# A change to a kernel

A Trainium2 kernel in raw Bass. Each change is traced through the code before it is run; then its result is given, and at the end why.

## The inputs

From the reference program:

~~~python
kernel_name = 'mk_prb_d1_jaxref_r4_3da668'
~~~

The reference program's inputs, by name, type and shape:

~~~text
L0_attn_x: float32 [4, 1024, 256]
L0_attn_gamma: float32 [256]
L0_attn_W_qkv: float32 [256, 3072]
L0_attn_W_gates: float32 [256, 16]
L0_attn_b_gates: float32 [16]
L0_attn_W_out: float32 [1024, 256]
L0_ffn_wqkv: float32 [2, 256, 1536]
L0_ffn_q_scale: float32 [2, 64]
L0_ffn_k_scale: float32 [2, 64]
L0_ffn_wo: float32 [2, 512, 256]
L0_ffn_ln_g: float32 [2, 256]
L0_ffn_ln_b: float32 [2, 256]
L0_ffn_w1: float32 [2, 256, 1364]
L0_ffn_b1: float32 [2, 1364]
L0_ffn_w2: float32 [2, 682, 256]
L0_ffn_b2: float32 [2, 256]
~~~

## The kernel

This version passes the check below. Parts that the changes do not touch are left out, as marked.

~~~python
from contextlib import ExitStack
import numpy as np
from concourse import mybir
F32 = mybir.dt.float32
F32R = mybir.dt.float32r
ALU = mybir.AluOpType
ACT = mybir.ActivationFunctionType
AXIS = mybir.AxisListType
P = 128
D = 256
CT = D // P
DH = 64
SEQ = 1024
BATCH = 4
TILES = 4
CHUNK = TILES * P
HALVES = SEQ // CHUNK
CHUNKS = BATCH * HALVES
PAIRS = 4
GROUP = 2 * PAIRS
GC = GROUP * DH
UNITS = 2 * PAIRS
HI, LO = 0, 1
PASSES = ((HI, HI), (HI, LO), (LO, HI))
MASKED = -1e30
VALUE, ZERO, VALUE_2 = range(3)
A_HEADS, A_WINDOW = 16, 64
A_GROUPS = A_HEADS // GROUP
A_INNER = A_HEADS * DH
def numbered(steps, sizes):
    first, n = {}, 0
    for step in steps:
        if step[0] in sizes:
# ... lines 34 to 36 left out
class Count:
    def __init__(self, sem, before, steps, sizes, unit=1, credit=0):
        self.sem, self.unit, self.credit = sem, unit, credit
        self.first0, self.before = numbered(before, sizes)
        self.first, self.each = numbered(steps, sizes)
    def number(self, it, step, i=0):
        return (self.first0 if it is None else self.first)[step] + i
    def past(self, it, step, i=0):
        return self.upto(it, self.number(it, step, i))
    def upto(self, it, n):
        if it is None:
            return self.credit + self.unit * (n + 1)
        return it * (self.unit * self.each) + (self.credit + self.unit * (self.before + n + 1))
def fill_steps(steps, sizes):
    return [(step, i) for step in steps if step[0] in sizes for i in range(sizes[step[0]])]
def key_tiles(half):
    for kt in range(-1 if half else 0, TILES):
# ... lines 54 to 73 stand in the diff
        minus_half = sb("minus_half", [P, TILES])
        x_tok = sb("x_tok", [P, TILES, D])
        xT = sb("xT", [P, 2, CT, CHUNK], F32R)
        q = sb("q", [P, A_GROUPS, PAIRS, CHUNK])
        o = sb("o", [P, A_GROUPS, 2, PAIRS, CHUNK], F32R)
        kT = sb("kT", [P, PAIRS, A_WINDOW + CHUNK])
# ... lines 80 to 87 stand in the diff
        mean_var = sb("mean_var", [P, TILES, 2])
        rstd = sb("rstd", [P, TILES])
        sumsq = sb("sumsq", [P, TILES])
# ... lines 91 to 144 stand in the diff
        hi_taken = count("hi_taken", highs)
        emptied = count("emptied", {kind: n for kind, n in fills.items() if kind not in wholes})
        copied = count("copied", wholes, credit=1)
        fills_before, fills_in = fill_steps(before, fills), fill_steps(steps, fills)
        def vacated(it, n):
            step, i = (fills_before if it is None else fills_in)[n]
            taken = copied if step[0] in wholes else emptied
            return taken.sem, taken.past(it, step, i)
# ... lines 153 to 159 stand in the diff
        o_emptied = count("o_emptied", {"values": 1}, credit=1)
        x_loaded = count("x_loaded", {"load_x": 1}, unit=16)
        bn_done = count("bn_done", {"norm_stats": 1})
        aggregated = count("aggregated", {"norm_stats": 1})
# ... lines 164 to 176 left out
        keys_back = count("keys_back", {"keys_back": 1}, unit=16, credit=1)
        y_loaded = count("y_loaded", {"load_y": 1}, unit=16)
        y_stored = count("y_stored", {"load_y": 1}, unit=16, credit=1)
        consts_loaded = nc.alloc_semaphore("a_consts_loaded")
# ... lines 181 to 187 stand in the diff
        zeroed = nc.alloc_semaphore("a_zeroed")
        CONSTS = 4
        pieces = []
# ... lines 191 to 201 left out
                return stages[i % 3][:, 0:shape[1]]
            return stages[i % 3][:, 0:shape[1] * shape[2]].rearrange("p (c n) -> p c n", n=shape[2])
        def prepared(it, h):
# ... lines 205 to 212 stand in the diff
            col = (2 * pair + head) * DH
            return values_of(half, group, tile)[:, col:col + DH]
        def like(source, place):
            if len(place.shape) == 2:
                return source[:]
            return source[:].rearrange("p (a b d) -> p a b d", a=place.shape[1], b=place.shape[2])
        block = ctx.enter_context(nc.Block())
# ... lines 220 to 226 stand in the diff
                sp.sem_inc(each.sem, 1)
            def load_x(it, h):
                if it is not None:
                    sp.wait_ge(filled.sem, filled.past(it, ("transpose_x", h - 1), CT - 1) if h else filled.upto(it, -1))
                sequence, half = prepared(it, h)
                sp.dma_start(x_tok[:], tokens_of(x, sequence, half)).then_inc(x_loaded.sem, 16)
            def store_normed(it, h):
                sp.wait_ge(x_normed.sem, x_normed.past(it, ("norm_apply", h)))
                sequence, half = prepared(it, h)
                sp.dma_start(tokens_of(normed, sequence, half, ahead=1), x_tok[:]).then_inc(normed_stored.sem, 16)
# ... lines 237 to 247 left out
            with sp.Fori(0, BATCH) as it:
                for step in steps:
# ... lines 250 to 254 left out
                    elif kind == "load_y":
                        sp.wait_ge(y_stored.sem, y_stored.upto(it, a - 1))
                        sp.sem_inc(sp_carried, 1)
                        sp.dma_start(y_tok[:], tokens_of(x, it, a)).then_inc(y_loaded.sem, 16)
                    elif kind == "keep_keys":
                        sp.wait_ge(copied.sem, copied.past(it, ("project_qk", a), 1) if a >= PAIRS else copied.upto(it, -1))
                        sp.sem_inc(sp_carried, 1)
                        sp.wait_ge(keys_kept.sem, keys_kept.upto(it, keys_kept.number(it, step) - 1))
# ... lines 263 to 274 stand in the diff
        @block.gpsimd
        def _(pool):
# ... lines 277 to 282 stand in the diff
            def rms_power(it, h):
                pool.wait_ge(ms_ready.sem, ms_ready.past(it, ("rms_scale", h)))
                nc.gpsimd.tensor_tensor(rms[:], rms[:], minus_half[:], ALU.pow).then_inc(rms_ready.sem, 1)
# ... lines 286 to 294 stand in the diff
                        power(it, a)
# ... lines 296 to 312 stand in the diff
        def _(pe):
            def take_bank(it, n):
                if n >= 3:
                    pe.wait_ge(*vacated(it, n - 3))
                elif it is not None:
                    pe.wait_ge(emptied.sem, emptied.upto(it, -1))
                    pe.wait_ge(copied.sem, copied.upto(it, -1))
                return bank[n % 3]
            def products(out, lhs, rhs, tiles):
                order = [(c, a, b) for c in range(tiles) for a, b in PASSES]
                for i, (c, a, b) in enumerate(order):
                    last = nc.tensor.matmul(out, lhs(c, a), rhs(c, b), start=(i == 0), stop=(i == len(order) - 1))
                return last
            def transpose_x(it, h):
                pe.wait_ge(x_ready.sem, x_ready.past(it, ("rms_apply", h)))
# ... lines 328 to 332 left out
            def gates(it, h):
# ... lines 334 to 339 left out
            def project_qk(it, a):
                k, pair = divmod(a, PAIRS)
                _, group = half_group(k)
                if k % A_GROUPS == 0 and pair == 0:
                    pe.wait_ge(emptied.sem, emptied.past(it, ("transpose_x", k // A_GROUPS - 1), CT - 1))
                for which in (0, 1):
                    out = take_bank(it, filled.number(it, ("project_qk", a), which))
                    col = which * A_INNER + (group * PAIRS + pair) * P
                    products(out[:], lambda c, part: wqkv[:, part, c, col:col + P], lambda c, part: xT[:, part, c, :],
                             CT).then_inc(filled.sem, 1)
            pe.wait_ge(consts_loaded, 16 * CONSTS)
            transpose_x(None, HALVES - 1)
            pe.wait_ge(stage_emptied, 5)
# ... lines 353 to 355 left out
            pe.wait_ge(stage_emptied, len(pieces))
            pe.wait_ge(zeroed, 1)
            with pe.Fori(0, BATCH) as it:
                for kind, a in steps:
# ... lines 360 to 413 stand in the diff
                        gates(it, a)
        def high_targets(it, kind, a):
            assert kind == "transpose_x"
            return [(lambda part, c=c: xT[:, part, c, :]) for c in range(CT)]
        def whole_targets(kind, a):
            if kind == "project_qk":
                k, pair = divmod(a, PAIRS)
# ... lines 421 to 430 stand in the diff
            act.sem_inc(copied.sem, 1)
            def take_high(it, kind, a):
                for i, place in enumerate(high_targets(it, kind, a)):
                    n = filled.number(it, (kind, a), i)
                    act.wait_ge(filled.sem, filled.upto(it, n))
                    nc.scalar.activation(place(HI), like(bank[n % 3], place(HI)), ACT.Copy).then_inc(hi_taken.sem, 1)
            def take_whole(it, kind, a):
                for i, place in enumerate(whole_targets(kind, a)):
# ... lines 439 to 444 stand in the diff
                    if it is not None or t:
                        act.wait_ge(squared.sem, squared.upto(it, squared.number(it, ("rms_sum", h), t) - 1))
                    nc.scalar.activation(square[:], x_tok[:, t, :], ACT.Square, accum_out=sumsq[:, t:t + 1]).then_inc(squared.sem, 1)
            def gates(it, h):
                act.wait_ge(gate_biased.sem, gate_biased.past(it, ("gates", h)))
                nc.scalar.activation(gate_in[:], gate_in[:], ACT.Exp, scale=-1.0).then_inc(gate_exped.sem, 1)
            for kind, a in before:
                if kind == "split":
                    act.wait_ge(staged[a % 3], 16 * (a // 3 + 1))
                    nc.scalar.activation(pieces[a][1], stage_of(a), ACT.Copy).then_inc(stage_hi_taken, 1)
# ... lines 455 to 462 left out
            with act.Fori(0, BATCH) as it:
                for kind, a in steps:
                    if kind == "project_qk" and PAIRS <= a < PAIRS * (A_GROUPS + 1):
# ... lines 466 to 478 stand in the diff
                    elif kind == "values":
                        _, group = half_group(a // PAIRS)
                        act.wait_ge(o_filled.sem, o_filled.past(it, (kind, a)))
                        nc.scalar.activation(o[:, group, HI, a % PAIRS, :], o_bank[:], ACT.Copy).then_inc(o_hi_taken.sem, 1)
# ... lines 483 to 487 left out
        def _(dve):
# ... lines 489 to 494 left out
            def norm_stats(it, h):
                dve.wait_ge(x_loaded.sem, x_loaded.past(it, ("load_x", h)))
# ... lines 497 to 499 left out
                dve.wait_ge(bn_done.sem, bn_done.past(it, ("norm_stats", h)))
# ... lines 501 to 504 left out
                dve.wait_ge(aggregated.sem, aggregated.past(it, ("norm_stats", h)))
                nc.vector.tensor_scalar(rstd[:], mean_var[:, :, 1], 1e-5, None, ALU.add).then_inc(var_ready.sem, 1)
            def norm_apply(it, h):
                dve.wait_ge(rstd_ready.sem, rstd_ready.past(it, ("norm_stats", h)))
# ... lines 509 to 512 left out
                dve.wait_ge(squared.sem, squared.past(it, ("rms_sum", h), TILES - 1))
                nc.vector.tensor_scalar(rms[:], sumsq[:], 1e-24, 1.0 / D, ALU.max, ALU.mult).then_inc(ms_ready.sem, 1)
            def rms_apply(it, h):
                dve.wait_ge(rms_ready.sem, rms_ready.past(it, ("rms_scale", h)))
                dve.wait_ge(normed_stored.sem, normed_stored.past(it, ("norm_apply", h)))
# ... lines 518 to 527 left out
                dve.wait_ge(gate_exped.sem, gate_exped.past(it, ("gates", h)))
                nc.vector.tensor_scalar(gate_in[:], gate_in[:], 1.0, None, ALU.add).then_inc(gate_plus_1.sem, 1)
                dve.wait_ge(gate_plus_1.sem, gate_plus_1.past(it, ("gates", h)))
# ... lines 531 to 533 left out
            for kind, a in before:
                if kind == "split":
                    _, hi, lo = pieces[a]
                    dve.wait_ge(stage_hi_taken, a + 1)
                    nc.vector.tensor_tensor(lo, stage_of(a), hi.bitcast(F32), ALU.subtract).then_inc(stage_emptied, 1)
                elif kind == "rms_apply":
                    dve.wait_ge(consts_loaded, 16 * CONSTS)
# ... lines 541 to 543 left out
                elif kind in highs:
                    take_low(None, kind, a)
# ... lines 546 to 580 stand in the diff
                        norm_apply(it, a)
                    elif kind == "rms_scale":
                        rms_scale(it, a)
# ... lines 584 to 587 left out
F_HEADS, F_WINDOW, F_DEPTH = 8, 128, 2
F_INNER = F_HEADS * DH
HID = D * 4 * 2 // 3
FH = 6
HT = -(-HID // FH)
# ... lines 593 to 596 left out
def ffn_phase(nc, layer, state_in, state_out, ahead_out, attended, wqkv_in, q_scale, k_scale, wo_in, ln_g, ln_b, w1_in, b1, w2_in, b2,
              masks, identity, tables_in):
    with ExitStack() as ctx:
        def sb(name, shape, dt=F32):
            return ctx.enter_context(nc.sbuf_tensor(f"f{layer}_{name}", shape, dt))
        NU = HALVES * UNITS
        wqkv = sb("wqkv", [P, 2, CT, 3 * F_INNER], F32R)
# ... lines 604 to 611 left out
        ident = sb("ident", [P, P])
        mask = sb("mask", [P, 2, 2 * P])
# ... lines 614 to 620 left out
        kT = sb("kT", [P, PAIRS, P + CHUNK])
        v = sb("v", [P, TILES, F_INNER])
        v_kept = sb("v_kept", [P, F_INNER])
        probT = sb("probT", [P, 2, 2 * TILES * P])
        u = sb("u", [P, 4, 2, CHUNK], F32R)
        prob = sb("prob", [P, 2, 2, 2, 2 * P])
# ... lines 627 to 635 left out
        neg_max = sb("neg_max", [P, 2, 2, 2])
        row_sum = sb("row_sum", [P, 2, 2, 2])
        row_inv = sb("row_inv", [P, 2, 2, 2])
        halves = prob[:].rearrange("p a b c d -> p (a b c d)").rearrange("p (s n) -> p s n", s=2)
        stages = [halves[:, 0], halves[:, 1], x1[:].rearrange("p t d -> p (t d)")]
        scores = [[ctx.enter_context(nc.psum_tensor(f"f{layer}_scores{i}{h}", [P, 2, 2 * P], F32)) for h in (0, 1)] for i in (0, 1)]
        bank = [ctx.enter_context(nc.psum_tensor(f"f{layer}_bank{i}", [P, 512], F32)) for i in range(3)]
        o_bank = ctx.enter_context(nc.psum_tensor(f"f{layer}_o_bank", [P, CHUNK], F32))
        y_banks = scores[1]
        steps = []
# ... lines 646 to 674 left out
        before = [("load_x", e), ("load_tables", e), ("split", 0), ("transpose_x", e), ("split", 1), ("split", 2), ("split", 3),
                  ("scale_tables", e), ("project_qk", t0), ("project_qk", t0 + 1), ("rope", t0), ("split", 4), ("project_qk", t0 + 2),
                  ("rope_sum", t0), ("rope", t0 + 1), ("split", 5), ("project_qk", t0 + 3), ("rope_sum", t0 + 1), ("rope", t0 + 2),
                  ("split", 6), ("transpose_qk", t0), ("project_v", e), ("rope_sum", t0 + 2), ("rope", t0 + 3), ("split", 7),
                  ("transpose_qk", t0 + 1), ("rope_sum", t0 + 3), ("split", 8), ("transpose_qk", t0 + 2), ("split", 9),
                  ("transpose_qk", t0 + 3), ("split", 10), ("split", 11)]
        def sem(name):
            return nc.alloc_semaphore(f"f{layer}_{name}")
        def count(name, sizes, unit=1, credit=0):
            return Count(sem(name), before, steps, sizes, unit, credit)
        fills = {"project_qk": 2, "project_v": TILES, "project_o": TILES, "transpose": 2, "transpose_x": CT, "transpose_h": CT,
                 "transpose_qk": 2, "up": 2}
        wholes = {kind: fills[kind] for kind in ("project_v", "transpose", "transpose_qk")}
        highs = {kind: n for kind, n in fills.items() if kind not in ("project_qk", "project_o", "up", *wholes)}
        filled = count("filled", fills)
        hi_taken = count("hi_taken", highs)
        emptied = count("emptied", {kind: n for kind, n in fills.items() if kind not in wholes})
        copied = count("copied", wholes, credit=1)
# ... lines 693 to 697 left out
        scored = count("scored", {"scores": 1})
        negated = count("negated", {"scores": 2})
        exped = count("exped", {"scores": 2}, credit=1)
        inverted = count("inverted", {"weigh": 1})
# ... lines 702 to 704 left out
        o_emptied = count("o_emptied", {"values": 1}, credit=1)
# ... lines 706 to 736 left out
        consts_loaded = sem("consts_loaded")
        staged = [sem(f"staged{i}") for i in range(3)]
        stage_hi_taken = sem("stage_hi_taken")
        stage_emptied = sem("stage_emptied")
        dve_carried, sp_carried, pool_carried = sem("dve_carried"), sem("sp_carried"), sem("pool_carried")
        zeroed = sem("zeroed")
        pieces = []
# ... lines 744 to 762 left out
        def values_of(half, tile):
            return v_kept[:] if tile < 0 or (half == 0 and tile == TILES - 1) else v[:, tile]
        def value_operand(half, tile, pair, head):
            col = (2 * pair + head) * DH
            return values_of(half, tile)[:, col:col + DH]
# ... lines 768 to 845 left out
                        sp.wait_ge(scored.sem, scored.past(it, ("scores", (a + 1) * UNITS - 1)))
# ... lines 847 to 882 left out
                pool.wait_ge(clamped.sem, clamped.past(it, ("project_qk", a)))
# ... lines 884 to 931 left out
            def take_bank(it, n):
                if n >= 3:
                    pe.wait_ge(*vacated(it, n - 3))
                elif it is not None:
                    pe.wait_ge(emptied.sem, emptied.upto(it, -1))
                    pe.wait_ge(copied.sem, copied.upto(it, -1))
                return bank[n % 3]
            def products(out, lhs, rhs, tiles):
                order = [(c, a, b) for c in range(tiles) for a, b in PASSES]
                for i, (c, a, b) in enumerate(order):
                    last = nc.tensor.matmul(out, lhs(c, a), rhs(c, b), start=(i == 0), stop=(i == len(order) - 1))
                return last
# ... lines 944 to 951 left out
                    pe.wait_ge(x_loaded.sem, x_loaded.past(it, ("load_x", a)))
# ... lines 953 to 992 left out
                        pe.wait_ge(exped.sem, exped.past(it, ("scores", a - 2), 1) if a >= 2 else exped.upto(it, -1))
# ... lines 994 to 1003 left out
                            pe.wait_ge(normalized.sem, normalized.past(it, ("weigh", a), head))
# ... lines 1005 to 1020 left out
                        pe.wait_ge(o_emptied.sem, o_emptied.past(it, ("values", PAIRS * (a + 1) - 1)))
# ... lines 1022 to 1041 left out
                            pe.wait_ge(exped.sem, exped.past(it, ("scores", (a // FH + 1) * UNITS - 1), 1))
# ... lines 1043 to 1072 left out
                        act.wait_ge(emptied.sem, emptied.past(it, ("project_qk", a - 1), which))
# ... lines 1074 to 1098 left out
                            act.wait_ge(negated.sem, negated.past(it, ("scores", a), head))
# ... lines 1100 to 1129 left out
                    dve.wait_ge(raw_taken.sem, raw_taken.past(it, ("project_qk", a), which))
                    nc.vector.tensor_reduce(norm[:, a % TILES, which, :], square[:, which, :].rearrange("p (h d) -> p h d", d=DH), AXIS.X,
                                            ALU.add).then_inc(emptied.sem, 1)
                dve.wait_ge(emptied.sem, emptied.past(it, ("project_qk", a), KEY))
# ... lines 1134 to 1145 left out
                dve.wait_ge(norm_ready.sem, norm_ready.past(it, ("project_qk", a)))
# ... lines 1147 to 1180 left out
                        dve.wait_ge(exped.sem, exped.past(it, ("scores", a), 1))
# ... lines 1182 to 1244 left out
def local_attention_program(nc, x, gamma, w_qkv, w_gates, b_gates, w_out, wqkv, q_scale, k_scale, wo, ln_g, ln_b, w1, b1, w2, b2,
# ... lines 1246 to 1248 left out
    attended = nc.dram_tensor("attended", [BATCH, SEQ, D], F32).ap()
# ... lines 1250 to 1253 left out
def window_masks(window):
    query, key = np.arange(P)[:, None], np.arange(2 * P)[None]
    distance = P + query - key
# ... lines 1257 to 1262 stand in the diff
    inv_freq = f(1) / f(10000) ** (half_idx / f(DH))
    t = np.arange(SEQ, dtype=f)
    freqs = t[:, None] * inv_freq[None, :]
    base = (half_idx + f(0.4 * DH)) / f(1.4 * DH)
    scale = base[None, :] ** ((t - SEQ // 2) / f(F_WINDOW // 2))[:, None]
    freqs, scale = (np.concatenate([a, a], axis=-1) for a in (freqs, scale))
# ... lines 1269 to 1272 left out
def kernel(L0_attn_x, L0_attn_gamma, L0_attn_W_qkv, L0_attn_W_gates, L0_attn_b_gates, L0_attn_W_out, L0_ffn_wqkv, L0_ffn_q_scale,
           L0_ffn_k_scale, L0_ffn_wo, L0_ffn_ln_g, L0_ffn_ln_b, L0_ffn_w1, L0_ffn_b1, L0_ffn_w2, L0_ffn_b2):
    import concourse.bacc as bacc
    from concourse.bass_utils import run_bass_kernel_spmd
    arrays = {
# ... lines 1278 to 1284 stand in the diff
    args = [nc.dram_tensor(name, a.shape, mybir.dt.from_np(a.dtype), kind="ExternalInput").ap() for name, a in arrays.items()]
    out = nc.dram_tensor("out", (BATCH, SEQ, D), F32, kind="ExternalOutput").ap()
    local_attention_program(nc, *args, out)
    return run_bass_kernel_spmd(nc, [arrays], core_ids=[0]).results[0]["out"]
~~~

## The check

Each version is built for the chip and then run in the instruction-level simulator with its race detector on. The run must end, and the outputs must be finite and agree with the reference within bounds. A version can fail by a data race, a semaphore race, a deadlock, NaN or inf, wrong values, a read of memory that it has not written, or a refusal by the build. The simulator fills memory that was never written with NaN and refuses most reads of bytes that still belong to an earlier tile.

## Change 1, to the kernel above

~~~diff
--- before.py
+++ after.py
@@ -54,20 +54,42 @@
         yield kt, max(2 * kt + 1, 0) * P, min(2 * kt + 3, 2 * TILES) * P, max(kt, 0) * P, min(kt + 2, TILES) * P
 def tokens_of(state, sequence, half, ahead=0):
     return state[sequence, ahead + half * CHUNK:ahead + (half + 1) * CHUNK, :].rearrange("(t p) d -> p t d", p=P)
+A_ORDER = [("scores", 0), ("softmax", 0), ("weigh", 0), ("keep_keys", 0), ("scores", 1), ("transpose", 0), ("softmax", 1), ("weigh", 1),
+           ("keep_keys", 1), ("project_v", 0), ("project_v", 1), ("project_v", 2), ("project_v", 3), ("load_x", 0), ("scores", 2), ("values", 0),
+           ("transpose", 1), ("softmax", 2), ("weigh", 2), ("keep_keys", 2), ("norm_stats", 0), ("norm_apply", 0), ("scores", 3), ("load_y", 0),
+           ("project_qk", 4), ("values", 1), ("transpose", 2), ("softmax", 3), ("weigh", 3), ("keep_keys", 3), ("rms_sum", 0), ("rms_scale", 0),
+           ("scores", 4), ("project_qk", 5), ("values", 2), ("transpose", 3), ("softmax", 4), ("weigh", 4), ("keep_keys", 4), ("keys_back", 8),
+           ("rms_apply", 0), ("scores", 5), ("project_qk", 6), ("values", 3), ("transpose", 4), ("softmax", 5), ("weigh", 5), ("keep_keys", 5),
+           ("keys_back", 9), ("project_v", 4), ("project_v", 5), ("project_v", 6), ("project_v", 7), ("scores", 6), ("values", 4),
+           ("project_qk", 7), ("project_out", 0), ("project_out", 1), ("project_out", 2), ("project_out", 3), ("transpose", 5), ("softmax", 6),
+           ("weigh", 6), ("keep_keys", 6), ("keys_back", 10), ("transpose_x", 0), ("gates", 0), ("scores", 7), ("project_qk", 8), ("values", 5),
+           ("transpose", 6), ("softmax", 7), ("weigh", 7), ("keep_keys", 7), ("keys_back", 11), ("scores", 8), ("project_qk", 9), ("values", 6),
+           ("transpose", 7), ("softmax", 8), ("weigh", 8), ("keys_back", 12), ("scores", 9), ("project_qk", 10), ("values", 7), ("transpose", 8),
+           ("softmax", 9), ("weigh", 9), ("keys_back", 13), ("project_v", 8), ("project_v", 9), ("project_v", 10), ("project_v", 11),
+           ("load_x", 1), ("scores", 10), ("values", 8), ("project_qk", 11), ("project_out", 4), ("project_out", 5), ("project_out", 6),
+           ("project_out", 7), ("transpose", 9), ("softmax", 10), ("weigh", 10), ("keys_back", 14), ("norm_stats", 1), ("norm_apply", 1),
+           ("scores", 11), ("load_y", 1), ("project_qk", 12), ("values", 9), ("transpose", 10), ("softmax", 11), ("weigh", 11),
+           ("keys_back", 15), ("rms_sum", 1), ("rms_scale", 1), ("scores", 12), ("project_qk", 13), ("values", 10), ("transpose", 11),
+           ("softmax", 12), ("weigh", 12), ("rms_apply", 1), ("scores", 13), ("project_qk", 14), ("values", 11), ("transpose", 12),
+           ("softmax", 13), ("weigh", 13), ("project_v", 12), ("project_v", 13), ("project_v", 14), ("project_v", 15), ("scores", 14),
+           ("values", 12), ("project_qk", 15), ("project_out", 8), ("project_out", 9), ("project_out", 10), ("project_out", 11),
+           ("transpose", 13), ("softmax", 14), ("weigh", 14), ("transpose_x", 1), ("gates", 1), ("scores", 15), ("project_qk", 16),
+           ("values", 13), ("transpose", 14), ("softmax", 15), ("weigh", 15), ("project_qk", 17), ("values", 14), ("transpose", 15),
+           ("project_qk", 18), ("values", 15), ("project_qk", 19), ("project_out", 12), ("project_out", 13), ("project_out", 14),
+           ("project_out", 15)]
 def attention_phase(nc, x, gamma, w_qkv, w_gates, b_gates, w_out, masks, identity, normed, hidden, attended):
     with ExitStack() as ctx:
         def sb(name, shape, dt=F32):
             return ctx.enter_context(nc.sbuf_tensor("a_" + name, shape, dt))
         BLOCKS = HALVES * A_GROUPS
-        NU = BLOCKS * UNITS
-        NP = BLOCKS * PAIRS
-        K0 = P - A_WINDOW
-        KEYS = A_WINDOW + P
+        BLOCK = A_WINDOW
+        SLOT = 3 * BLOCK
+        PROBS = TILES * SLOT + BLOCK
         wqkv = sb("wqkv", [P, 2, CT, 3 * A_INNER], F32R)
         wout = sb("wout", [P, 2, A_INNER // P, D], F32R)
         wgate = sb("wgate", [P, 2, CT, A_HEADS], F32R)
         ident = sb("ident", [P, P])
-        mask = sb("mask", [P, 2, KEYS])
+        mask = sb("mask", [P, 2, P])
         gamma_row = sb("gamma_row", [P, D])
         bgate_row = sb("bgate_row", [P, A_HEADS])
         zero_rows = sb("zero_rows", [BATCH, D])
@@ -80,8 +102,8 @@
         k_kept = sb("k_kept", [P, A_GROUPS, PAIRS, A_WINDOW])
         v = sb("v", [P, TILES, GC])
         v_kept = sb("v_kept", [P, A_GROUPS, GC])
-        probT = sb("probT", [P, 2, 2 * TILES * P])
-        prob = sb("prob", [P, 2, 2, 2, 2 * P])
+        probT = sb("probT", [P, 2, 2, PROBS])
+        prob = sb("prob", [P, 2, 2, TILES, P])
         y_tok = sb("y_tok", [P, TILES, D])
         square = sb("square", [P, D], mybir.dt.bfloat16)
         bn = sb("bn", [P, TILES, 6])
@@ -91,54 +113,22 @@
         rms = sb("rms", [P, TILES])
         gate_in = sb("gate_in", [P, TILES, A_HEADS])
         gate = sb("gate", [P, HALVES, TILES, A_HEADS])
-        neg_max = sb("neg_max", [P, 2, 2, 2])
-        row_sum = sb("row_sum", [P, 2, 2, 2])
-        row_inv = sb("row_inv", [P, 2, 2, 2])
+        neg_max = sb("neg_max", [P, 2, 2, TILES])
+        row_sum = sb("row_sum", [P, 2, 2, TILES])
+        row_inv = sb("row_inv", [P, 2, 2, TILES])
         halves = prob[:].rearrange("p a b c d -> p (a b c d)").rearrange("p (s n) -> p s n", s=2)
         stages = [halves[:, 0], halves[:, 1], y_tok[:].rearrange("p t d -> p (t d)")]
-        scores = [[ctx.enter_context(nc.psum_tensor(f"a_scores{i}{h}", [P, 2, 2 * P], F32)) for h in (0, 1)] for i in (0, 1)]
+        scores = [[ctx.enter_context(nc.psum_tensor(f"a_scores{i}{h}", [P, TILES, P], F32)) for h in (0, 1)] for i in (0, 1)]
         bank = [ctx.enter_context(nc.psum_tensor(f"a_bank{i}", [P, 512], F32)) for i in range(3)]
         o_bank = ctx.enter_context(nc.psum_tensor("a_o_bank", [P, CHUNK], F32))
-        prepare = {2: "load_x", 4: "norm_stats", 5: "norm_apply", 6: "rms_sum", 7: "rms_scale", 9: "rms_apply",
-                   12: "transpose_x", 13: "gates"}
-        steps = []
-        for s in range(NU + 3):
-            k, r = divmod(s, UNITS)
-            if s < NU:
-                steps.append(("scores", s))
-            if s % (2 * UNITS) == 6 and s < NU:
-                steps.append(("load_y", s // (2 * UNITS)))
-            if r == 6:
-                steps.append(("project_qk", PAIRS * (k + 1)))
-            elif r in (0, 2) and k >= 1:
-                steps.append(("project_qk", PAIRS * k + 1 + r // 2))
-            if r == 4 and k >= 1:
-                steps.append(("project_out", k - 1))
-            if s >= 4 and s % 2 == 0:
-                steps.append(("values", (s - 4) // 2))
-            if r == 4 and k >= 1:
-                steps.append(("project_qk", PAIRS * k + 3))
-            if 2 <= s < NU + 2:
-                steps.append(("transpose", s - 2))
-            if s < NU:
-                steps += [("softmax", s), ("weigh", s)]
-            if r % 2 == 1 and k < A_GROUPS:
-                steps.append(("keep_keys", s // 2))
-            if r % 2 == 1 and A_GROUPS - 1 <= k < BLOCKS - 1:
-                steps.append(("keys_back", PAIRS * (k + 1) + r // 2))
-            if r == 2 and k < BLOCKS:
-                steps.append(("project_v", k))
-            for h in range(HALVES):
-                if s - 2 * UNITS * h in prepare:
-                    steps.append((prepare[s - 2 * UNITS * h], h))
-        steps += [("project_qk", PAIRS * BLOCKS + 3), ("project_out", BLOCKS - 1)]
+        steps = list(A_ORDER)
         e, a0 = HALVES - 1, PAIRS * BLOCKS
         before = [("load_x", e), ("norm_stats", e), ("norm_apply", e), ("rms_sum", e), ("rms_scale", e), ("split", 0), ("rms_apply", e),
                   ("split", 1), ("transpose_x", e), ("split", 2), ("split", 3), ("split", 4), ("gates", e), ("project_qk", a0), ("split", 5),
                   ("project_qk", a0 + 1), ("split", 6), ("project_qk", a0 + 2), ("split", 7), ("project_qk", a0 + 3), ("split", 8)]
         def count(name, sizes, unit=1, credit=0):
             return Count(nc.alloc_semaphore("a_" + name), before, steps, sizes, unit, credit)
-        fills = {"project_qk": 2, "project_v": TILES, "project_out": TILES, "transpose": 2, "transpose_x": CT, "gates": 1}
+        fills = {"project_qk": 2, "project_v": 1, "project_out": 1, "transpose": 2, "transpose_x": CT, "gates": 1}
         wholes = {kind: fills[kind] for kind in ("project_qk", "project_v", "transpose")}
         highs = {kind: n for kind, n in fills.items() if kind not in ("project_out", "gates", *wholes)}
         filled = count("filled", fills)
@@ -153,7 +143,7 @@
         scored = count("scored", {"scores": 1})
         negated = count("negated", {"scores": 2})
         exped = count("exped", {"scores": 2}, credit=1)
-        inverted = count("inverted", {"weigh": 1})
+        inverted = count("inverted", {"weigh": 2})
         normalized = count("normalized", {"weigh": 2})
         o_filled = count("o_filled", {"values": 1})
         o_hi_taken = count("o_hi_taken", {"values": 1})
@@ -181,7 +171,7 @@
         staged = [nc.alloc_semaphore(f"a_staged{i}") for i in range(3)]
         stage_hi_taken = nc.alloc_semaphore("a_stage_hi_taken")
         stage_emptied = nc.alloc_semaphore("a_stage_emptied")
-        dve_carried, sp_carried, pool_carried = (nc.alloc_semaphore(f"a_{name}_carried") for name in ("dve", "sp", "pool"))
+        dve_carried, sp_carried, pool_carried, pe_carried = (nc.alloc_semaphore(f"a_{name}_carried") for name in ("dve", "sp", "pool", "pe"))
         zero_rows_ready = nc.alloc_semaphore("a_zero_rows_ready")
         zero_rows_stored = nc.alloc_semaphore("a_zero_rows_stored")
         exponent_ready = nc.alloc_semaphore("a_exponent_ready")
@@ -205,8 +195,12 @@
             return 0 if it is None else (it + (h + 1) // HALVES) % BATCH, (h + 1) % HALVES
         def half_group(k):
             return (k // A_GROUPS) % HALVES, k % A_GROUPS
-        def unit_place(u):
-            return u // UNITS, u % UNITS // 2, 2 * (u % 2)
+        def blocks_of(row):
+            return row.rearrange("p (t s c) -> p t s c", t=TILES, c=BLOCK)
+        def lower_probs(head, turn):
+            return blocks_of(probT[0:BLOCK, turn, head, BLOCK:PROBS])[:, :, 0:2, :]
+        def upper_probs(head, turn):
+            return blocks_of(probT[BLOCK:P, turn, head, 0:PROBS - BLOCK])[:, :, 0:3:2, :]
         def values_of(half, group, tile):
             return v_kept[:, group] if tile < 0 or (half == 0 and tile == TILES - 1) else v[:, tile]
         def value_operand(half, group, tile, pair, head):
@@ -220,7 +214,7 @@
         @block.sync
         def _(sp):
             sp.dma_start(ident[:], identity).then_inc(consts_loaded, 16)
-            sp.dma_start(mask[:], masks.rearrange("s p k -> p s k")[:, :, K0:2 * P]).then_inc(consts_loaded, 16)
+            sp.dma_start(mask[:], masks.rearrange("s p k -> p s k")).then_inc(consts_loaded, 16)
             sp.dma_start(gamma_row[:], gamma.unsqueeze(0).broadcast_to([P, D])).then_inc(consts_loaded, 16)
             sp.dma_start(bgate_row[:], b_gates.unsqueeze(0).broadcast_to([P, A_HEADS])).then_inc(consts_loaded, 16)
             for each in (y_stored, keys_kept, keys_back):
@@ -263,12 +257,12 @@
                         sp.dma_start(k_kept[:, a // PAIRS, a % PAIRS, :], kT[:, a % PAIRS, CHUNK:CHUNK + A_WINDOW]).then_inc(keys_kept.sem, 16)
                     elif kind == "keys_back":
                         k, pair = divmod(a, PAIRS)
-                        sp.wait_ge(scored.sem, scored.past(it, ("scores", UNITS * (k - 1) + 2 * pair + 1)))
+                        sp.wait_ge(scored.sem, scored.past(it, ("scores", PAIRS * (k - 1) + pair)))
                         sp.wait_ge(keys_back.sem, keys_back.upto(it, keys_back.number(it, step) - 1))
                         sp.dma_start(kT[:, pair, 0:A_WINDOW], k_kept[:, k % A_GROUPS, pair, :]).then_inc(keys_back.sem, 16)
-                    elif kind == "project_out" and a % A_GROUPS == A_GROUPS - 1:
-                        sp.wait_ge(emptied.sem, emptied.past(it, step, TILES - 1))
-                        sp.dma_start(tokens_of(attended, it, a // A_GROUPS), y_tok[:]).then_inc(y_stored.sem, 16)
+                    elif kind == "project_out" and a // TILES % A_GROUPS == A_GROUPS - 1 and a % TILES == TILES - 1:
+                        sp.wait_ge(emptied.sem, emptied.past(it, step))
+                        sp.dma_start(tokens_of(attended, it, a // (A_GROUPS * TILES)), y_tok[:]).then_inc(y_stored.sem, 16)
             sp.wait_ge(y_stored.sem, y_stored.upto(BATCH, -1))
             sp.wait_ge(normed_stored.sem, normed_stored.upto(BATCH, -1))
             sp.wait_ge(zero_rows_stored, 16 * 2)
@@ -277,6 +271,8 @@
             pool.memset(zero_rows[:], 0.0).then_inc(zero_rows_ready, 1)
             pool.memset(minus_half[:], -0.5).then_inc(exponent_ready, 1)
             pool.memset(kT[:, :, 0:A_WINDOW], 0.0)
+            pool.memset(v_kept[:], 0.0)
+            pool.memset(probT[:], 0.0).then_inc(zeroed, 1)
             def power(it, h):
                 pool.wait_ge(var_ready.sem, var_ready.past(it, ("norm_stats", h)))
                 nc.gpsimd.tensor_tensor(rstd[:], rstd[:], minus_half[:], ALU.pow).then_inc(rstd_ready.sem, 1)
@@ -286,9 +282,6 @@
             pool.wait_ge(exponent_ready, 1)
             power(None, HALVES - 1)
             rms_power(None, HALVES - 1)
-            pool.wait_ge(stage_emptied, len(pieces))
-            pool.memset(prob[:, :, :, :, 0:K0], 0.0).then_inc(zeroed, 1)
-            pool.wait_ge(zeroed, 1)
             with pool.Fori(0, BATCH) as it:
                 for kind, a in steps:
                     if kind == "norm_stats":
@@ -296,17 +289,17 @@
                     elif kind == "rms_scale":
                         rms_power(it, a)
                     elif kind == "weigh":
-                        k, pair, tile = unit_place(a)
+                        k, pair = divmod(a, PAIRS)
                         half, group = half_group(k)
-                        if a % (2 * UNITS) == 0:
+                        if a % (A_GROUPS * PAIRS) == 0:
                             pool.wait_ge(gated.sem, gated.upto(it, half - 1))
-                        pool.wait_ge(inverted.sem, inverted.past(it, (kind, a)))
-                        pool.sem_inc(pool_carried, 1)
                         for head in (0, 1):
                             h = group * GROUP + 2 * pair + head
-                            for t in (0, 1):
-                                part = prob[:, a % 2, head, t, K0:2 * P]
-                                last = nc.gpsimd.tensor_scalar(part, part, row_inv[:, a % 2, head, t:t + 1], gate[:, half, tile + t, h:h + 1],
+                            pool.wait_ge(inverted.sem, inverted.past(it, (kind, a), head))
+                            pool.sem_inc(pool_carried, 1)
+                            for t in range(TILES):
+                                part = prob[:, a % 2, head, t, :]
+                                last = nc.gpsimd.tensor_scalar(part, part, row_inv[:, a % 2, head, t:t + 1], gate[:, half, t, h:h + 1],
                                                                ALU.mult, ALU.mult)
                             last.then_inc(normalized.sem, 1)
         @block.tensor
@@ -360,54 +353,59 @@
                     if kind == "project_qk":
                         project_qk(it, a)
                     elif kind == "scores":
-                        k, pair, tile = unit_place(a)
+                        k, pair = divmod(a, PAIRS)
                         half, group = half_group(k)
-                        if tile == 0:
-                            pe.wait_ge(copied.sem, copied.past(it, ("project_qk", PAIRS * k + pair), 1) if k else copied.upto(it, -1))
-                            if half:
-                                pe.wait_ge(keys_back.sem, keys_back.past(it, ("keys_back", PAIRS * k + pair)))
+                        pe.wait_ge(copied.sem, copied.past(it, ("project_qk", PAIRS * k + pair), 1) if k else copied.upto(it, -1))
+                        if half:
+                            pe.wait_ge(keys_back.sem, keys_back.past(it, ("keys_back", PAIRS * k + pair)))
                         pe.wait_ge(exped.sem, exped.past(it, ("scores", a - 2), 1) if a >= 2 else exped.upto(it, -1))
-                        for t in (0, 1):
-                            col = (tile + t) * P
-                            for head in (0, 1):
-                                rows = slice(DH * head, DH * (head + 1))
-                                mm = nc.tensor.matmul(scores[a % 2][head][:, t, K0:2 * P], q[rows, group, pair, col:col + P],
-                                                      kT[rows, pair, col:col + KEYS], start=True, stop=True)
+                        pe.sem_inc(pe_carried, 1)
+                        for t in range(TILES):
+                            for b in (0, 1):
+                                col = t * P + b * BLOCK
+                                for head in (0, 1):
+                                    rows = slice(DH * head, DH * (head + 1))
+                                    keys = kT[rows, pair, col:col + P].rearrange("p (s c) -> p s c", c=BLOCK)
+                                    out = scores[a % 2][head][b * BLOCK:(b + 1) * BLOCK, t, :].rearrange("p (s c) -> p s c", c=BLOCK)
+                                    mm = nc.tensor.matmul(out, q[rows, group, pair, col:col + BLOCK], keys if b else keys[:, ::-1, :],
+                                                          start=True, stop=True)
                         mm.then_inc(scored.sem, 1)
                     elif kind == "transpose":
                         for head in (0, 1):
                             out = take_bank(it, filled.number(it, (kind, a), head))
                             pe.wait_ge(normalized.sem, normalized.past(it, ("weigh", a), head))
-                            for j in range(4):
-                                last = nc.tensor.transpose(out[:, j * P:(j + 1) * P], prob[:, a % 2, head, j // 2, (j % 2) * P:(j % 2 + 1) * P],
-                                                           ident[:])
+                            for t in range(TILES):
+                                last = nc.tensor.transpose(out[:, t * P:(t + 1) * P], prob[:, a % 2, head, t, :], ident[:])
                             last.then_inc(filled.sem, 1)
                     elif kind == "values":
                         k, pair = divmod(a, PAIRS)
                         half, group = half_group(k)
-                        pe.wait_ge(copied.sem, copied.past(it, ("transpose", 2 * a + 1), 1))
+                        pe.wait_ge(copied.sem, copied.past(it, ("transpose", a), 1))
                         pe.wait_ge(o_emptied.sem, o_emptied.upto(it, a - 1))
-                        order = list(key_tiles(half))
-                        for i, (tile, p0, p1, o0, o1) in enumerate(order):
+                        order = [(t, BLOCK + t * SLOT, t * P, min(SLOT, CHUNK - t * P)) for t in range(TILES)]
+                        if half:
+                            order = [(-1, 0, 0, BLOCK)] + order
+                        for i, (tile, p0, o0, n) in enumerate(order):
                             for head in (0, 1):
-                                mm = nc.tensor.matmul(o_bank[DH * head:DH * (head + 1), o0:o1], value_operand(half, group, tile, pair, head),
-                                                      probT[:, head, p0:p1], start=(i == 0), stop=(i == len(order) - 1),
+                                mm = nc.tensor.matmul(o_bank[DH * head:DH * (head + 1), o0:o0 + n], value_operand(half, group, tile, pair, head),
+                                                      probT[:, a % 2, head, p0:p0 + n], start=(i == 0), stop=(i == len(order) - 1),
                                                       skip_group_check=True)
                         mm.then_inc(o_filled.sem, 1)
                     elif kind == "project_v":
-                        _, group = half_group(a)
-                        for t in range(TILES):
-                            out = take_bank(it, filled.number(it, (kind, a), t))
-                            col = 2 * A_INNER + group * GC
-                            products(out[:], lambda c, part: xT[:, part, c, t * P:(t + 1) * P], lambda c, part: wqkv[:, part, c, col:col + GC],
-                                     CT).then_inc(filled.sem, 1)
+                        k, t = divmod(a, TILES)
+                        _, group = half_group(k)
+                        out = take_bank(it, filled.number(it, (kind, a)))
+                        col = 2 * A_INNER + group * GC
+                        products(out[:], lambda c, part: xT[:, part, c, t * P:(t + 1) * P], lambda c, part: wqkv[:, part, c, col:col + GC],
+                                 CT).then_inc(filled.sem, 1)
                     elif kind == "project_out":
-                        _, group = half_group(a)
-                        pe.wait_ge(o_emptied.sem, o_emptied.past(it, ("values", PAIRS * (a + 1) - 1)))
-                        for t in range(TILES):
-                            out = take_bank(it, filled.number(it, (kind, a), t))
-                            products(out[:, 0:D], lambda c, part: o[:, group, part, c, t * P:(t + 1) * P],
-                                     lambda c, part: wout[:, part, group * PAIRS + c, :], PAIRS).then_inc(filled.sem, 1)
+                        k, t = divmod(a, TILES)
+                        _, group = half_group(k)
+                        if t == 0:
+                            pe.wait_ge(o_emptied.sem, o_emptied.past(it, ("values", PAIRS * (k + 1) - 1)))
+                        out = take_bank(it, filled.number(it, (kind, a)))
+                        products(out[:, 0:D], lambda c, part: o[:, group, part, c, t * P:(t + 1) * P],
+                                 lambda c, part: wout[:, part, group * PAIRS + c, :], PAIRS).then_inc(filled.sem, 1)
                     elif kind == "transpose_x":
                         transpose_x(it, a)
                     elif kind == "gates":
@@ -421,10 +419,8 @@
                 _, group = half_group(k)
                 return [q[:, group, pair, :], kT[:, pair, A_WINDOW:A_WINDOW + CHUNK]]
             if kind == "project_v":
-                half, group = half_group(a)
-                return [values_of(half, group, t) for t in range(TILES)]
-            assert kind == "transpose"
-            return [probT[:, head, a % 2 * 4 * P:(a % 2 + 1) * 4 * P] for head in (0, 1)]
+                k, t = divmod(a, TILES)
+                return [values_of(*half_group(k), t)]
         @block.scalar
         def _(act):
             act.sem_inc(exped.sem, 1)
@@ -439,6 +435,12 @@
                     n = filled.number(it, (kind, a), i)
                     act.wait_ge(filled.sem, filled.upto(it, n))
                     nc.scalar.activation(place, bank[n % 3][:], ACT.Copy).then_inc(copied.sem, 1)
+            def take_probs(it, a):
+                for head in (0, 1):
+                    n = filled.number(it, ("transpose", a), head)
+                    act.wait_ge(filled.sem, filled.upto(it, n))
+                    nc.scalar.activation(lower_probs(head, a % 2), blocks_of(bank[n % 3][0:BLOCK]), ACT.Copy)
+                    nc.scalar.activation(upper_probs(head, a % 2), blocks_of(bank[n % 3][BLOCK:P]), ACT.Copy).then_inc(copied.sem, 1)
             def rms_sum(it, h):
                 act.wait_ge(x_normed.sem, x_normed.past(it, ("norm_apply", h)))
                 for t in range(TILES):
@@ -466,13 +468,15 @@
                         act.wait_ge(keys_kept.sem, keys_kept.past(it, ("keep_keys", a - PAIRS)))
                     if kind in highs:
                         take_high(it, kind, a)
+                    elif kind == "transpose":
+                        take_probs(it, a)
                     elif kind in wholes:
                         take_whole(it, kind, a)
                     elif kind == "softmax":
                         for head in (0, 1):
                             act.wait_ge(negated.sem, negated.past(it, ("scores", a), head))
-                            for t in (0, 1):
-                                e = nc.scalar.activation(prob[:, a % 2, head, t, K0:2 * P], scores[a % 2][head][:, t, K0:2 * P], ACT.Exp,
+                            for t in range(TILES):
+                                e = nc.scalar.activation(prob[:, a % 2, head, t, :], scores[a % 2][head][:, t, :], ACT.Exp,
                                                          bias=neg_max[:, a % 2, head, t:t + 1], scale=-1.0,
                                                          accum_out=row_sum[:, a % 2, head, t:t + 1])
                             e.then_inc(exped.sem, 1)
@@ -546,35 +550,35 @@
             with dve.Fori(0, BATCH) as it:
                 for kind, a in steps:
                     if kind == "scores":
-                        k, _, tile = unit_place(a)
-                        half, _ = half_group(k)
+                        half, _ = half_group(a // PAIRS)
                         dve.wait_ge(scored.sem, scored.past(it, (kind, a)))
                         dve.sem_inc(dve_carried, 1)
                         for head in (0, 1):
-                            for t in (0, 1):
-                                s = scores[a % 2][head][:, t, K0:2 * P]
-                                m = nc.vector.tensor_tensor_reduce(out=s, in0=s, in1=mask[:, min(half * TILES + tile + t, 1)], scale=-DH ** -0.5,
+                            for t in range(TILES):
+                                s = scores[a % 2][head][:, t, :]
+                                m = nc.vector.tensor_tensor_reduce(out=s, in0=s, in1=mask[:, min(half * TILES + t, 1)], scale=-DH ** -0.5,
                                                                    scalar=3e38, op0=ALU.add, op1=ALU.min,
                                                                    accum_out=neg_max[:, a % 2, head, t:t + 1])
                             m.then_inc(negated.sem, 1)
                     elif kind in highs:
                         take_low(it, kind, a)
                     elif kind == "weigh":
-                        dve.wait_ge(exped.sem, exped.past(it, ("scores", a), 1))
-                        nc.vector.reciprocal(row_inv[:, a % 2], row_sum[:, a % 2]).then_inc(inverted.sem, 1)
+                        for head in (0, 1):
+                            dve.wait_ge(exped.sem, exped.past(it, ("scores", a), head))
+                            nc.vector.reciprocal(row_inv[:, a % 2, head], row_sum[:, a % 2, head]).then_inc(inverted.sem, 1)
                     elif kind == "values":
                         _, group = half_group(a // PAIRS)
                         dve.wait_ge(o_hi_taken.sem, o_hi_taken.past(it, (kind, a)))
                         nc.vector.tensor_tensor(o[:, group, LO, a % PAIRS, :], o_bank[:], o[:, group, HI, a % PAIRS, :].bitcast(F32),
                                                 ALU.subtract).then_inc(o_emptied.sem, 1)
                     elif kind == "project_out":
-                        half, group = half_group(a)
-                        if group == 0:
+                        k, t = divmod(a, TILES)
+                        half, group = half_group(k)
+                        if group == 0 and t == 0:
                             dve.wait_ge(y_loaded.sem, y_loaded.past(it, ("load_y", half)))
-                        for t in range(TILES):
-                            n = filled.number(it, (kind, a), t)
-                            dve.wait_ge(filled.sem, filled.upto(it, n))
-                            nc.vector.tensor_tensor(y_tok[:, t, :], bank[n % 3][:, 0:D], y_tok[:, t, :], ALU.add).then_inc(emptied.sem, 1)
+                        n = filled.number(it, (kind, a))
+                        dve.wait_ge(filled.sem, filled.upto(it, n))
+                        nc.vector.tensor_tensor(y_tok[:, t, :], bank[n % 3][:, 0:D], y_tok[:, t, :], ALU.add).then_inc(emptied.sem, 1)
                     elif kind == "norm_stats":
                         norm_stats(it, a)
                     elif kind == "norm_apply":
@@ -1257,6 +1261,13 @@
     other = np.where((distance >= 0) & (distance <= window), 0.0, MASKED)
     first = np.where(key < P, MASKED, other)
     return np.stack([first, other]).astype(np.float32)
+def block_masks():
+    query, key = np.arange(P)[:, None], np.arange(P)[None]
+    place = np.where(query < A_WINDOW, (key + A_WINDOW) % P, key)
+    distance = A_WINDOW + query % A_WINDOW - place
+    other = np.where((distance >= 0) & (distance <= A_WINDOW), 0.0, MASKED)
+    first = np.where((query < A_WINDOW) & (place < A_WINDOW), MASKED, other)
+    return np.stack([first, other]).astype(np.float32)
 def rotary_tables():
     f = np.float32
     half_idx = np.arange(0, DH, 2, dtype=f)
@@ -1278,7 +1289,7 @@
         "x": L0_attn_x, "gamma": L0_attn_gamma, "w_qkv": L0_attn_W_qkv, "w_gates": L0_attn_W_gates, "b_gates": L0_attn_b_gates,
         "w_out": L0_attn_W_out, "wqkv": L0_ffn_wqkv, "q_scale": L0_ffn_q_scale, "k_scale": L0_ffn_k_scale, "wo": L0_ffn_wo,
         "ln_g": L0_ffn_ln_g, "ln_b": L0_ffn_ln_b, "w1": L0_ffn_w1, "b1": L0_ffn_b1, "w2": L0_ffn_w2, "b2": L0_ffn_b2,
-        "gated_masks": window_masks(A_WINDOW), "layer_masks": window_masks(F_WINDOW), "identity": np.eye(P, dtype=np.float32),
+        "gated_masks": block_masks(), "layer_masks": window_masks(F_WINDOW), "identity": np.eye(P, dtype=np.float32),
         "tables": rotary_tables()}
     arrays = {f"in_{name}": np.ascontiguousarray(a) for name, a in arrays.items()}
     nc = bacc.Bacc("TRN2", target_bir_lowering=False, num_devices=1)
~~~

### Trace

1. The hunks, in order.
- `A_ORDER` is a literal step list. `NU`, `NP`, `K0`, `KEYS` go; `BLOCK`=64, `SLOT`=192, `PROBS`=832 come; mask becomes [P,2,128].
- `probT` is [P,2,2,832] and `prob` [P,2,2,4,128]; the statistics tiles widen to 4; a scores bank holds [P,4,128]; the generated order is removed.
- `project_v` and `project_out` fill one bank per step; `inverted` counts 2 per weigh; `pe_carried` is new.
- `lower_probs`, `upper_probs`, the mask load, and the SP indices for `keys_back` and the store of `attended`.
- Pool: memsets of `v_kept` and `probT` replace that of `prob`, with its two waits; weigh goes per head.
- PE: scores in 64-query blocks, transposes, values, `project_v`, `project_out`.
- ACT: `take_probs`, softmax. DVE: scores, weigh, `project_out`. Host: `block_masks`.

2. Space. `probT` goes from 8192 to 13312 B per partition, mask from 1536 to 1024, the three statistics tiles gain 96 B in all, and `prob` stays at 8192: a net 4704 B. The large tiles: wqkv 49152, wout 16384, q 16384, o 32768, xT 8192, kT 9216, k_kept 2048, v 8192, v_kept 4096, probT 13312, prob 8192, x_tok and y_tok 8192, about 5 KB of small ones. That is near 182000 B against about 208 KiB. PSUM is 4 scores + 3 banks + o_bank, each 2 KiB: eight banks exactly. The stages still get 1024 floats per half of `prob`.

3. Scores geometry. Column c of `kT` is key c-64 of the half. Tile t, block b has queries from col=128t+64b and `kT[rows, pair, col:col + P]`, so keys col-64 to col+63: previous block, own block. The last col is 448, ending at 576, the width of kT. For b=0 `keys[:, ::-1, :]` puts own block first; for b=1 previous comes first. Is the reversed dim legal? It is a free-dim step of -64 on the moving operand, with partitions still dim 0; the Trainium skill gives no rule against that. Whether the builder slices that way is not printed, and this stays a small risk.

4. Do the scores matmuls meet in a bank? Head 0 uses rows 0-63 and bank `scores[..][0]`; head 1 uses rows 64-127 and the other bank. Two row tiles therefore never write one bank. Blocks b=0 and b=1 write different quadrants. Each matmul is its own group with start and stop; its start clears bits, not earlier columns' data (the Trainium skill's PSUM page). All 128 partitions and 512 columns are written before DVE reads.

5. Masks. Query below 64: `place=(key+64)%P`, so columns 0-63 have place 64-127 (own) and columns 64-127 place 0-63 (previous), matching the reversal. Query at least 64: place=key. Distance is 64+query%64-place, kept within 0..64 as before. `first` masks only previous keys of the lower queries, and only half 0 tile 0 selects it. An own key at distance 0 always remains, so no row sum is zero.

6. Transposed layout. Rows 0-63 of a transposed tile are key block 2t for query blocks 2t and 2t+1. Rows 64-127 are key 2t-1 in columns 0-63 (query 2t) and key 2t+1 in columns 64-127. `lower_probs` writes at 64+192t, slots 0 and 1. `upper_probs` writes at 192t, which is slot 2 of value tile t-1, and at 192t+128, which is slot 1 of value tile t. Values tile t reads from 64+192t the queries 2t, 2t+1, 2t+2: right places. Upper slot 0 and lower slot 2 are never copied and need zeros; `pool.memset(probT[:], 0.0)` supplies them. Tile -1 reads 0:64: lower zeros, upper key -1. The last tile has n=min(192,128)=128, ending at 768. Views are [64,4,2,64] on both sides.

7. Accumulation in `o_bank`. Half 0: t=0 starts columns 0-191, t=1 adds at 128-191 and overwrites 192-319, where bits are clear; t=3 ends at 512. Half 1 starts with columns 0-63, and tile 0 adds there and overwrites the rest. The two heads use different quadrants. No column is missed.

8. Is the memset seen in time? `zeroed` is raised by the probT memset; PE waits `zeroed` before its loop, and ACT touches `probT` only after `filled` from looped transposes. The kT and v_kept memsets come earlier on Pool without increments. Each Q7 core finishes its share of one before the next, and completion needs all eight cores, so the last completion covers them. The removed stage wait on Pool: Pool now reaches `prob` only through `inverted`, behind PE's `stage_emptied` wait, scores and softmax. That closes it.

9. Reuse of `probT[a%2]`. ACT writes it for transpose a after `filled`; PE issued values a-2 before transpose a (values 0 before transpose 1, values 14 before transpose 15), and matmuls complete in program order. Values a waits `copied` of transpose a, head 1. The first of the two activations carries no increment, but ScalarE is strict FIFO and the increment sits on the second.

10. Per-head weigh. DVE waits `exped` index head; ACT increments once per head after four exps. `inverted` and its Pool wait both use 2 per step. Could DVE overwrite `row_inv[a%2]` while Pool reads it for a-2? Transpose a-2 waits `normalized` of both heads and stands before scores a in PE order (transpose 0 before scores 2, transpose 13 before scores 15), and weigh a hangs on scores a. The same chain protects `prob`, `row_sum` and `neg_max`.

11. Keys. `project_qk` a overwrites pair a%4 after scores a-4: qk 4 follows scores 3, qk 7 follows scores 6, qk 16 follows scores 15. ACT's wait on keep_keys a-4 finds it earlier: qk 8 after keep 4, qk 11 after keep 7. `keys_back` 8 waits scores 4, 11 waits scores 7, 15 waits scores 11, all earlier in the list. Its k_kept source is ready because scores 4 needs qk 4 copied, which needed keep 0.

12. Values and inputs. project_v 4-7 follows values 3 and precedes values 4; 8-11 follows values 7; 12-15 follows values 11. transpose_x 0 comes after qk 7 and project_v 7, before qk 8; transpose_x 1 after qk 15 and project_v 15, before qk 16. project_out 0 waits values 3, project_out 12 waits values 15: both earlier. The store fires at a=7 and a=15, two per iteration, matching y_stored's count; load_y 1 follows project_out 7. Group 1 of `o` is rewritten by values 12, after project_out 4-7.

13. Deadlock or ring trouble? Every wait traced points to the same step or an earlier one in a list all engines walk. Bank waits use `vacated(it, n - 3)` with the new sizes, and n<3 waits for everything before. gates 0 precedes weigh 8, whose wait needs it. The list holds qk 4-19, project_v and project_out 0-15, transposes and values 0-15 complete. Removed names in unprinted lines cannot be tested.

14. Forecast: no fault follows from the printed lines. The riskiest access is the values read of the never-copied `probT` slots, closed by the memset and PE's `zeroed` wait; the reversed key view is the residual build risk. A pass is expected.

Verdict before the run: it passes the check (chance of passing: 86 in 100).

### Result

The version failed with a data race.

~~~text
RaceCondition: Single-core race (core 0)
READ(a_v) without proper synchronization with prior op WRITE(a_v) which is Activation instruction #46, but this READ is only synchronized with Activation instructions through #45.
Prior Instruction I-2409 : ACT Activation wait:S[a_filled]>=R[Activation_tmp_2406] out=[dt.float32@a_v_set+512:[[2048, 128], [1, 512]]] in=[dt.float32@a_bank0_set:[[512, 128], [1, 512]], 0, 1, 0] func=ActivationFunctionType.Copy  update:S[a_copied]++1
Current Instruction I-792 :  PE Matmult out=[dt.float32@a_o_bank_set+128:[[512, 64], [1, 192]]] in=[dt.float32@a_probT_set+256:[[3328, 128], [1, 192]], dt.float32@a_v_set+512:[[2048, 128], [1, 64]]] start_tensor_calc=False stop_tensor_calc=False tile_size=(128, 64) tile_position=(0, 0) 
~~~

## Trying a fix

PE reads `a_v` at element 512, tile 1 of `v`, needing Activation #46; its waits cover only #45. At `values` 0 the copy wait counts to `transpose` 0, head 1. `A_ORDER` puts `transpose` 0 before `project_v` 0 to 3, whose copies therefore come later. The bank wait of `project_v` 3 covers the copy of `project_v` 0, so tile 0 is safe; tiles 1 to 3 are not. Formerly `values` 0 waited for `transpose` 1, behind all four copies; the changed wait on `("transpose", a)` exposed the fault. `values` 4, 8 and 12 have the same order. At pair 0 the wait must reach the block's last `project_v`, which also covers the earlier transpose. Changing that wait mends all four blocks and keeps the list.

~~~diff
--- before.py
+++ after.py
@@ -381,5 +381,5 @@
                         k, pair = divmod(a, PAIRS)
                         half, group = half_group(k)
-                        pe.wait_ge(copied.sem, copied.past(it, ("transpose", a), 1))
+                        pe.wait_ge(copied.sem, copied.past(it, ("transpose", a), 1) if pair else copied.past(it, ("project_v", TILES * (k + 1) - 1)))
                         pe.wait_ge(o_emptied.sem, o_emptied.upto(it, a - 1))
                         order = [(t, BLOCK + t * SLOT, t * P, min(SLOT, CHUNK - t * P)) for t in range(TILES)]
~~~

For a = 0, 4, 8 and 12 the wait now names `project_v` 3, 7, 11 and 15. Each stands after its transpose and before the values step, so ACT's ordered increments cover both `probT` and `v`, without a cycle. Later pairs wait for transposes behind those copies. No count or space changes. The remaining risk is a second fault hidden by this early stop, likely in the new geometry or a left-out line. Chance of passing: 86 in 100.

The patched version passed the check.

The pass confirms that the wait at pair 0 removes the reported race, and the check found no second fault behind it; the patched version was not run on a chip. The patch cures the fault. It keeps the new step list and gives up only a start of the first products (tile 0, and before it tile -1 in half 1) before all four copies are done. Moving each block's `project_v` steps ahead of its first transpose in `A_ORDER` would be another place to mend.

## Why change 1 failed

The rule is that a wait on a shared counting semaphore covers only increments up to the awaited number, and `copied` counts in list order over `project_qk`, `project_v` and `transpose`. A wait named after a transpose protects `v` only while that transpose stands behind the `project_v` steps. The removed index `("transpose", 2 * a + 1)` kept it so. The Trainium skill's architecture page says engines synchronize only through semaphores, so a chip could multiply stale `v`; not run.

The trace in hindsight. Step 12 fell short: "project_v 4-7 follows values 3 and precedes values 4" settles only the order of PE steps. The data reaches `v` through a ScalarE copy, and no wait for that copy was sought. Step 9 quoted the deciding wait, "Values a waits `copied` of transpose a, head 1", but used it for `probT` alone, and step 14 likewise named only the `probT` operand of the values matmul as the risk. Its forecast, "no fault follows from the printed lines", was false: the printed list and wait hold the fault.

Reading the list from `("transpose", 0)` to `("values", 0)` and numbering the `copied` increments would have shown the gap. In the old generator project_v k stood at s=8k+2, transpose 8k+1 at s=8k+3 and values 4k at s=8k+4, so the old wait covered the `v` copies as well.

Step 13's walk could show that waits can be met, not that every read has one.

To carry over. When a change reorders steps or alters the index of a wait on a shared counting semaphore, recount for each operand of the consumer, not only the one the wait names, whether the awaited number still includes that operand's copy. If it does not, another wait must cover the copy, as the bank wait of `project_v` 3 did for tile 0.
